# All eight PSUM banks declared as one tensor, with an extra register-addressed matmul in the routing count step

A Trainium2 kernel in raw Bass, reviewed for correctness before it was run.

## The reference

~~~python
import numpy as np
import jax
import jax.numpy as jnp
def _softmax(x, axis=-1):
    return jax.nn.softmax(x, axis=axis)
def _gelu(x):
    return jax.nn.gelu(x, approximate=True)
def _silu(x):
    return jax.nn.silu(x)
def _sigmoid(x):
    return jax.nn.sigmoid(x)
def _layernorm(x, axis=-1, eps=1e-05):
    m = jnp.mean(x, axis=axis, keepdims=True)
    v = jnp.var(x, axis=axis, keepdims=True)
    return (x - m) / jnp.sqrt(v + eps)
def _scatter_add(tgt, idx, src, axis=0):
    return tgt.at[idx].add(src)
def _segment_sum(src, seg, n):
    return jax.ops.segment_sum(src, seg, n)
kernel_name = 'mk_gps_d1_gnn_r16_c138eb'
def setup_inputs(seed: int=0):
    np.random.seed(seed)
    _w = jnp.asarray
    def _rec_inputs():
        import jax
        import jax.numpy as jnp
        _gk = jax.random.key(seed)
        x = -0.0001126 + 1 * jax.random.normal(jax.random.fold_in(_gk, 1), (625, 768), jnp.float32)
        _s = jax.random.randint(jax.random.fold_in(_gk, 2), (10000,), 0, 625, jnp.int32)
        _d = jax.random.randint(jax.random.fold_in(_gk, 3), (10000,), 0, 625, jnp.int32)
        _loop = jnp.arange(625, dtype=jnp.int32)
        src = jnp.concatenate([_s, _d, _loop])
        dst = jnp.concatenate([_d, _s, _loop])
        _o = jnp.argsort(dst, stable=True)
        src = src[_o]
        dst = dst[_o]
        return (x, src, dst)
    x, src, dst = _rec_inputs()
    def _L0_gnn_setup():
        import jax, jax.numpy as jnp
        import numpy as np
        N_NODES = 625
        N_EDGES = 6250
        DIM = 768
        key = jax.random.key(seed)
        k1, k2, k3, k4 = jax.random.split(key, 4)
        x = jax.random.normal(k1, (N_NODES, DIM), dtype=jnp.float32)
        edge_index = jax.random.randint(k2, (2, N_EDGES), 0, N_NODES, dtype=jnp.int32)
        W = jax.random.normal(k3, (DIM, DIM), dtype=jnp.float32) / np.sqrt(DIM)
        b = jnp.zeros((DIM,), dtype=jnp.float32)
        return {'x': x, 'edge_index': edge_index, 'W': W, 'b': b}
    _L0_gnn_all = _L0_gnn_setup()
    _L0_gnn_in = {k: v for k, v in _L0_gnn_all.items() if k in ('W', 'b')}
    del _L0_gnn_all
    def _L0_mix_setup():
        import math
        import jax, jax.numpy as jnp
        import numpy as np
        NUM_HEADS = 12
        EPS = 0.0001
        def softmax_kernel_features(data, proj, is_query):
            d = data.shape[-1]
            data_normalizer = 1.0 / math.sqrt(math.sqrt(d))
            ratio = 1.0 / math.sqrt(proj.shape[0])
            data_dash = jnp.einsum('bhnd,md->bhnm', data_normalizer * data, proj)
            diag_data = jnp.sum(jnp.square(data), axis=-1, keepdims=True) * 0.5 * data_normalizer * data_normalizer
            if is_query:
                stab = jnp.max(data_dash, axis=-1, keepdims=True)
            else:
                stab = jnp.max(data_dash)
            return ratio * (jnp.exp(data_dash - diag_data - stab) + EPS)
        key = jax.random.key(seed)
        k0, k1, k2, k3, k4 = jax.random.split(key, 5)
        B, N, C, H = (8, 256, 768, NUM_HEADS)
        hd = C // H
        m = int(hd * math.log(hd))
        x = jax.random.normal(k0, (B, N, C), dtype=jnp.float32)
        W_qkv = jax.random.normal(k1, (C, 3 * C), dtype=jnp.float32) / math.sqrt(C)
        W_proj = jax.random.normal(k2, (C, C), dtype=jnp.float32) / math.sqrt(C)
        b_proj = jnp.zeros((C,), dtype=jnp.float32)
        proj_mat = jax.random.normal(k3, (m, hd), dtype=jnp.float32)
        return {'x': x, 'W_qkv': W_qkv, 'W_proj': W_proj, 'b_proj': b_proj, 'proj_mat': proj_mat}
    _L0_mix_all = _L0_mix_setup()
    _L0_mix_in = {k: v for k, v in _L0_mix_all.items() if k in ('W_qkv', 'W_proj', 'b_proj', 'proj_mat')}
    del _L0_mix_all
    def _L0_ffn_setup():
        import jax, jax.numpy as jnp
        import numpy as np
        SEQ, BATCH, EMBED = (1024, 2, 768)
        E = 16
        FFN_H = 1536
        K_SHARED = 1
        K_ROUTE = 3
        LN_EPS = 1e-05
        NEG_INF = -1000000000.0
        key = jax.random.key(seed)
        ks = jax.random.split(key, 4)
        x = jax.random.normal(ks[0], (SEQ, BATCH, EMBED), dtype=jnp.float32)
        gate_w = jax.random.normal(ks[1], (EMBED, E), dtype=jnp.float32) * 0.02
        gate_b = jnp.zeros((E,), jnp.float32)
        fc1_w = jax.random.normal(ks[2], (E, EMBED, FFN_H), dtype=jnp.float32) * 0.02
        fc1_b = jnp.zeros((E, FFN_H), jnp.float32)
        ln_w = jnp.ones((E, FFN_H), jnp.float32)
        ln_b = jnp.zeros((E, FFN_H), jnp.float32)
        fc2_w = jax.random.normal(ks[3], (E, FFN_H, EMBED), dtype=jnp.float32) * 0.02
        fc2_b = jnp.zeros((E, EMBED), jnp.float32)
        return {'x': x, 'gate_w': gate_w, 'gate_b': gate_b, 'fc1_w': fc1_w, 'fc1_b': fc1_b, 'ln_w': ln_w, 'ln_b': ln_b, 'fc2_w': fc2_w, 'fc2_b': fc2_b}
    _L0_ffn_all = _L0_ffn_setup()
    _L0_ffn_in = {k: v for k, v in _L0_ffn_all.items() if k in ('gate_w', 'gate_b', 'fc1_w', 'fc1_b', 'ln_w', 'ln_b', 'fc2_w', 'fc2_b')}
    del _L0_ffn_all
    return {'x': x, 'src': src, 'dst': dst, 'L0_gnn_W': _L0_gnn_in['W'], 'L0_gnn_b': _L0_gnn_in['b'], 'L0_mix_W_qkv': _L0_mix_in['W_qkv'], 'L0_mix_W_proj': _L0_mix_in['W_proj'], 'L0_mix_b_proj': _L0_mix_in['b_proj'], 'L0_mix_proj_mat': _L0_mix_in['proj_mat'], 'L0_ffn_gate_w': _L0_ffn_in['gate_w'], 'L0_ffn_gate_b': _L0_ffn_in['gate_b'], 'L0_ffn_fc1_w': _L0_ffn_in['fc1_w'], 'L0_ffn_fc1_b': _L0_ffn_in['fc1_b'], 'L0_ffn_ln_w': _L0_ffn_in['ln_w'], 'L0_ffn_ln_b': _L0_ffn_in['ln_b'], 'L0_ffn_fc2_w': _L0_ffn_in['fc2_w'], 'L0_ffn_fc2_b': _L0_ffn_in['fc2_b']}
def reference(x, src, dst, L0_gnn_W, L0_gnn_b, L0_mix_W_qkv, L0_mix_W_proj, L0_mix_b_proj, L0_mix_proj_mat, L0_ffn_gate_w, L0_ffn_gate_b, L0_ffn_fc1_w, L0_ffn_fc1_b, L0_ffn_ln_w, L0_ffn_ln_b, L0_ffn_fc2_w, L0_ffn_fc2_b):
    import jax
    import jax.numpy as jnp
    def _L0_gnn_ref(x, edge_index, W, b):
        import jax, jax.numpy as jnp
        import numpy as np
        N_NODES = 625
        N_EDGES = 6250
        DIM = 768
        n = x.shape[0]
        loop = jnp.arange(n, dtype=edge_index.dtype)
        src = jnp.concatenate([edge_index[0], loop])
        dst = jnp.concatenate([edge_index[1], loop])
        deg = jax.ops.segment_sum(jnp.ones_like(dst, dtype=x.dtype), dst, num_segments=n)
        deg_inv_sqrt = jnp.where(deg > 0, jax.lax.rsqrt(deg), 0.0)
        norm = deg_inv_sqrt[src] * deg_inv_sqrt[dst]
        h = x @ W
        msg = h[src] * norm[:, None]
        out = jax.ops.segment_sum(msg, dst, num_segments=n)
        return out + b
    def _L0_mix_ref(x, W_qkv, W_proj, b_proj, proj_mat):
        import math
        import jax, jax.numpy as jnp
        import numpy as np
        NUM_HEADS = 12
        EPS = 0.0001
        def softmax_kernel_features(data, proj, is_query):
            d = data.shape[-1]
            data_normalizer = 1.0 / math.sqrt(math.sqrt(d))
            ratio = 1.0 / math.sqrt(proj.shape[0])
            data_dash = jnp.einsum('bhnd,md->bhnm', data_normalizer * data, proj)
            diag_data = jnp.sum(jnp.square(data), axis=-1, keepdims=True) * 0.5 * data_normalizer * data_normalizer
            if is_query:
                stab = jnp.max(data_dash, axis=-1, keepdims=True)
            else:
                stab = jnp.max(data_dash)
            return ratio * (jnp.exp(data_dash - diag_data - stab) + EPS)
        B, N, C = x.shape
        H = NUM_HEADS
        hd = C // H
        qkv = (x @ W_qkv).reshape(B, N, 3, H, hd)
        qkv = jnp.transpose(qkv, (2, 0, 3, 1, 4))
        q, k, v = (qkv[0], qkv[1], qkv[2])
        q1 = softmax_kernel_features(q, proj_mat, is_query=True)
        k1 = softmax_kernel_features(k, proj_mat, is_query=False)
        kv = jnp.einsum('bhnm,bhnd->bhmd', k1, v)
        ksum = jnp.sum(k1, axis=2)
        z = 1.0 / jnp.einsum('bhnm,bhm->bhn', q1, ksum)
        out = jnp.einsum('bhnm,bhmd->bhnd', q1, kv) * z[..., None]
        out = jnp.transpose(out, (0, 2, 1, 3)).reshape(B, N, C)
        return out @ W_proj + b_proj
    def _L0_ffn_ref(x, gate_w, gate_b, fc1_w, fc1_b, ln_w, ln_b, fc2_w, fc2_b):
        import jax, jax.numpy as jnp
        import numpy as np
        SEQ, BATCH, EMBED = (1024, 2, 768)
        E = 16
        FFN_H = 1536
        K_SHARED = 1
        K_ROUTE = 3
        LN_EPS = 1e-05
        NEG_INF = -1000000000.0
        S, B, D = x.shape
        T = S * B
        xf = x.reshape(T, D)
        scores = xf @ gate_w + gate_b
        scores = scores.at[:, :K_SHARED].set(NEG_INF)
        probs = jax.nn.softmax(scores, axis=-1)
        topv, topi = jax.lax.top_k(probs, K_ROUTE)
        combine = jnp.zeros((T, E), xf.dtype)
        combine = combine.at[jnp.arange(T)[:, None], topi].add(topv)
        combine = combine.at[:, :K_SHARED].add(1.0)
        h = jnp.einsum('td,edh->eth', xf, fc1_w) + fc1_b[:, None, :]
        h = jax.nn.gelu(h, approximate=False)
        mu = h.mean(-1, keepdims=True)
        var = h.var(-1, keepdims=True)
        h = (h - mu) * jax.lax.rsqrt(var + LN_EPS) * ln_w[:, None, :] + ln_b[:, None, :]
        y = jnp.einsum('eth,ehd->etd', h, fc2_w) + fc2_b[:, None, :]
        out = jnp.einsum('te,etd->td', combine, y)
        return out.reshape(S, B, D)
    edge_index = jnp.stack([src, dst])
    xn = _layernorm(x, axis=-1)
    x = x + _L0_gnn_ref(xn, edge_index, L0_gnn_W, L0_gnn_b) + _L0_mix_ref(xn[None], L0_mix_W_qkv, L0_mix_W_proj, L0_mix_b_proj, L0_mix_proj_mat)[0]
    x = x + _L0_ffn_ref(_layernorm(x, axis=-1)[None], L0_ffn_gate_w, L0_ffn_gate_b, L0_ffn_fc1_w, L0_ffn_fc1_b, L0_ffn_ln_w, L0_ffn_ln_b, L0_ffn_fc2_w, L0_ffn_fc2_b)[0]
    return x
_drawn_inputs = setup_inputs
def setup_inputs(seed=0):
    import zlib
    import numpy as np
    out = dict(_drawn_inputs(seed))
    spreads = {'L0_gnn_b': (0.0, 0.1),
     'L0_mix_b_proj': (0.0, 0.1),
     'L0_ffn_gate_b': (0.0, 0.1),
     'L0_ffn_fc1_b': (0.0, 0.1),
     'L0_ffn_ln_w': (1.0, 0.2),
     'L0_ffn_ln_b': (0.0, 0.1),
     'L0_ffn_fc2_b': (0.0, 0.1)}
    factors = {}
    for name, (base, spread) in spreads.items():
        noise = np.random.default_rng([zlib.crc32(name.encode()), seed]).standard_normal(out[name].shape)
        drawn = base * np.exp(spread * noise) if base else spread * noise
        out[name] = jnp.asarray(drawn.astype(out[name].dtype))
    for name, factor in factors.items():
        out[name] = (out[name] * factor).astype(out[name].dtype)
    return out
~~~

## The kernel before

This version passed the check below.

Parts that the change does not touch are left out, as marked.

~~~python
import math
from contextlib import ExitStack
import concourse.bass as bass
from concourse import mybir
F32 = mybir.dt.float32
F32R = mybir.dt.float32r
BF16 = mybir.dt.bfloat16
F16 = mybir.dt.float16
I32 = mybir.dt.int32
U32 = mybir.dt.uint32
ALU = mybir.AluOpType
ACT = mybir.ActivationFunctionType
AX = mybir.AxisListType
N, D = 625, 768
TP, NT = 125, 5
C = D // 128
EDGES = 20625
ET = EDGES // TP
HALF = 313
PACK = 4096
CHUNK, CHUNKS = 28, 5
LASTC = ET - CHUNK * CHUNKS
TILES = ET
RING = 4
H, HD, M = 12, 64, 266
MAIN = 256
TAIL = M - MAIN
TAILS = H * TAIL
MC = 112
LR = 96
E, F = 16, 1536
FC = F // 128
LN_EPS, FEAT_EPS = 1e-5, 1e-4
NEG = -1e9
TOPK = 3
SLOTS = 128
BLOCKS = NT + (E - 1) + (N * TOPK - (E - 1)) // SLOTS
TW = BLOCKS + 2
ROUND = 12582912.0
EXPERT, LAST_OF, NEW_BEFORE = range(3)
RMAX = bass.bass_isa.ReduceOp.max
AHEAD = [(0, 1, 2), (3, 4), (5,), (), (), ()]
TSPLIT = [(0, 320), (320, N)]
FIRST_TILES, PAUSE, STEPS_WITH_TILES = 18, 4, 90
WIDE = 100
GATE = 96
GATES_TOGETHER = NT - 1
FIXED = NT - 1
KEY_SQUARES_FROM, DEGREES_FROM, QUERY_SQUARES_FROM = 14, 34, 44
HALVES = [("h", 0), ("h", 1), ("v", 0), ("v", 1), ("k", 0), ("k", 1), ("q", 0), ("q", 1)]
POOL_W1 = 0
END_TURN_AT = 6
# ... lines 53 to 69 left out
STEP_TILES = spread_tiles()
# ... lines 71 to 92 left out
def gps_kernel(nc, x, src, dst, gnn_w, gnn_b, w_qkv, w_proj, b_proj, proj_mat, gate_w, gate_b,
               fc1_w, fc1_b, ln_w, ln_b, fc2_w, fc2_b, out, xn2_dram, table_dram):
    ctx = ExitStack()
    with ctx:
        base0 = (nc.sbuf_base + 31) // 32 * 32
# ... lines 98 to 106 left out
        LOOP = 27 * KB6
# ... lines 108 to 116 left out
        SMALL = LOOP + 30720 + 3104
# ... lines 118 to 143 left out
        adj = at("adj", 150016, [TP, NT, 2 * HALF])
        hrow = at("hrow", 162560, [TP, NT, D])
        wpb = at("wpb", 147456, [128, 2, D])
        wpa = at("wpa", 132128, [128, 4, D])
        xs = at("xs", 184320, [TP, NT, D])
        ohs = at("ohs", 104192, [TP, RING, N], BF16)
        ohd = at("ohd", 109216, [TP, RING, HALF + 1], BF16)
        pk = at("pk", 111744, [TP, NT, HALF])
        pkh = at("pkh", 177920, [TP, NT, HALF])
        iota_n = at("iota_n", 118016, [TP, N], F16)
        iota_i = at("iota_i", 146944, [TP, N], I32)
        bias2 = at("bias2", 66560, [TP, 2, D], F32)
        sqk = at("sqk", 18432, [128, C, N])
        sqq = at("sqq", 0, [128, C, N])
        r0 = 24 * KB6
        def rt(name, shape, dt=F32):
            nonlocal r0
            size = 4 if dt != BF16 else 2
            t = at(name, r0, shape, dt)
            r0 += (math.prod(shape[1:]) * size + 31) // 32 * 32
            return t
        cmp1 = rt("cmp1", [TP, NT, E, E], BF16)
        cmp2 = rt("cmp2", [TP, NT, E, E], BF16)
        bcmp = rt("bcmp", [128, TW, E])
        assert r0 >= 147456 + 2 * D * 4
        sc = rt("sc", [TP, NT, E])
        pr = rt("pr", [TP, NT, E])
        mx = rt("mx", [TP, NT])
        rank = rt("rank", [TP, NT, E])
        comb = rt("comb", [TP, NT, E])
        member = rt("member", [TP, NT, E], BF16)
        pos = rt("pos", [TP, NT, E])
        quo = rt("quo", [TP, NT, E])
        pick = rt("pick", [TP, 2, NT, E])
        slotf = rt("slotf", [TP, TOPK, NT])
        total = rt("total", [128, NT, E])
        nblk = rt("nblk", [128, E])
        base = rt("base", [128, E])
        btmp = rt("btmp", [128, E, E])
        biota_i = rt("biota_i", [128, TW], I32)
        biota = rt("biota", [128, TW])
        bsum = rt("bsum", [128, TW])
        gateb = rt("gateb", [TP, E])
        gatew = rt("gatew", [128, C * E + GATE - E])
        padt = rt("padt", [128, TW, 2], I32)
        selw = rt("selw", [128, E, 128], BF16)
        assert r0 <= LOOP, r0 - LOOP
        bl = at("bl", 0, [80, F + D])
        padrow = at("padrow", 4 * KB6, [1, D])
        prow = at("prow", 177920, [MC, 3, 2 * HD])
        lnrow = at("lnrow", 177920 + 1536, [LR, 4, 128])
        s0 = SMALL
        def small(name, shape, dt=F32):
            nonlocal s0
            size = 2 if dt in (BF16, F16) else 4
            t = at(name, s0, shape, dt)
            s0 += (math.prod(shape[1:]) * size + 31) // 32 * 32
            return t
        assert SMALL >= 184320 + NT * D * 4
        ident = small("ident", [128, 128])
        lnwb = small("lnwb", [128, 2, E, FC])
        lnw, lnb = lnwb[:, 0, :, :], lnwb[:, 1, :, :]
        src_i = at("src_i", s0, [TP, 2, ET], I32)
        ef = at("ef", s0 + 1344, [TP, 3, ET])
        bsplit = small("bsplit", [128, F + D], BF16)
        projt = at("projt", s0, [128, M])
        nbias = at("nbias", s0 + 1472, [TP, 4, 60])
        lnst = at("lnst", s0 + 1472, [TP, NT, 2, 6])
        lnmv = at("lnmv", s0 + 1728, [TP, NT, 2])
        lnrs = at("lnrs", s0 + 1792, [TP, 5, NT])
        sel2 = at("sel2", s0 + 3488, [128, WIDE + 10])
        diag = at("diag", s0 + 2496, [TAILS, H])
        dinv = at("dinv", s0 + 2752, [TP, 5, NT])
        kmax = at("kmax", s0 + 2880, [128, 4])
        rden = at("rden", s0 + 2592, [TP, 2, 6])
        prefix = at("prefix", s0 + 2944, [TP, 128], BF16)
        onesb = at("onesb", s0 + 3200, [TP, 128], BF16)
        kmax5 = at("kmax5", s0 + 3456, [TP, 5])
        s0 += 4096
        table = small("table", [128, TW, 2], I32)
        shared = small("shared", [128, NT, 2], I32)
        sharedf = small("sharedf", [128, NT])
        pair = at("pair", s0, [TP, TOPK, NT, 2], I32)
        slot = at("slot", s0 + 160, [TP, TOPK, NT], U32)
        tri = at("tri", s0 + 256, [128, E, E], BF16)
        s0 += 768
        btab = small("btab", [128, 3, TW + 1], I32)
        st6 = small("st6", [128, 3, 6])
        mv = small("mv", [128, 2])
        rs = small("rs", [128, 4])
        gidx = small("gidx", [128, 1], U32)
        sidx = small("sidx", [128, 2], U32)
        xpad = small("xpad", [128, C])
        ones = small("ones", [128, WIDE])
        assert base0 + s0 <= nc.sbuf_usable_end, (base0 + s0, nc.sbuf_usable_end)
        bank = [ctx.enter_context(nc.psum_tensor(f"bank{b}", [128, 512], F32)) for b in range(8)]
        hid_ps = bank[0:3]
        tr_ps = bank[3:6]
        y_ps = bank[6:8]
        def sem(name):
            return ctx.enter_context(nc.semaphore(name))
        plan, uses, turn = {}, [0] * 8, 0
        def groups(keys, banks):
            nonlocal turn
            for key in keys:
                b = banks[turn % len(banks)]
                turn += 1
                uses[b] += 1
                plan[key] = (b, uses[b])
        R3, R8 = [5, 6, 7], list(range(8))
        T8 = [("c", c) for c in range(C)] + [("l", 0), ("l", 4)]
        groups([("pt", 0)], R3)
        groups([("xt",) + k for k in T8], R3)
        groups([("lt", 0)], R3)
        groups([("h", i, s) for s in range(2) for i in range(NT)], R3)
        groups([("v", i, s) for s in range(2) for i in range(NT)], R3)
        groups([("k", o, s) for o in range(C) for s in range(2)], R3)
        groups([("q", o, s) for o in range(C) for s in range(2)], R3)
        turn = 0
        groups([("sqk", 0), ("deg", 0), ("sqq", 0)], [0, 1, 2])
        groups([("ddk", i, h) for i in range(NT) for h in range(H)], R8)
        groups([("gnn", i, s) for i in range(NT) for s in range(2)], R8)
        for g in range(2):
            groups([("kvt", g)], R8)
            for h in range(6 * g, 6 * g + 6):
                groups([("kv", h)], R8)
                if h % 2:
                    groups([("ddq", 0, h - 1), ("ddq", 0, h)], R8)
        turn = 0
        R6 = [0, 1, 2, 3, 4, 5]
        for i in range(NT):
            groups([("q1t", i, 0)], R6)
            for p in range(H // 2):
                if p + 1 < H // 2:
                    groups([("q1t", i, p + 1)], R6)
                if p == 2:
                    groups([("tail", i)], R6)
                if i + 1 < NT:
                    groups([("ddq", i + 1, 2 * r + k) for r in AHEAD[p] for k in range(2)], R6)
        for i in range(NT):
            before_o, turn = turn, 0
            groups([("o", i, 0), ("o", i, 1)], [6, 7])
            turn = before_o
        turn = 0
        groups([("at",) + k for k in T8], R8)
        def two(name, i, banks):
            for s in range(2):
                groups([(name, i, s)], [banks[s]])
        two("pj", 0, (0, 1))
        two("pj", 1, (6, 7))
        two("x2", 0, (3, 4))
        two("pj", 2, (0, 1))
        groups([("gate", 0)], [5])
        two("x2", 1, (3, 4))
        two("pj", 3, (6, 7))
        two("x2", 2, (3, 4))
        two("x2", 3, (6, 7))
        two("pj", 4, (6, 7))
        two("x2", 4, (6, 7))
        groups([("gate", 1)], [7])
        groups([("cnt", 0)], [6])
        groups([("pos", 0)], [7])
        full = [sem(f"full{b}") for b in range(8)]
        free = [sem(f"free{b}") for b in range(8)]
        def fill(pe, key):
            b, n = plan[key]
            if n > 1:
                pe.wait_ge(free[b], n - 1)
            return bank[b]
        def filled(last, key):
            last.then_inc(full[plan[key][0]], 1)
        def read(eng, key):
            b, n = plan[key]
            eng.wait_ge(full[b], n)
            return bank[b]
        def emptied(ins, key):
            ins.then_inc(free[plan[key][0]], 1)
        def sems(names):
            return [sem(n) for n in names.split()]
        ld_x = [sem(f"ld_x{i}") for i in range(NT)]
        ld_idx, ld_bias, ld_proj, ld_gate, ld_ln, ld_wp, ld_eb, ld_gb, ld_table = sems(
            "ld_idx ld_bias ld_proj ld_gate ld_ln ld_wp ld_eb ld_gb ld_table")
        st_x1 = [sem(f"st_x1_{i}") for i in range(NT)]
        st_xn2 = [sem(f"st_xn2_{i}") for i in range(NT)]
        st_padrow, st_pad, st_slot = sems("st_padrow st_pad st_slot")
        ld_w = {name: sem(f"ld_w_{name}") for name in "hvkq"}
        const_ok, route_const, sel_ok, dve_own, passed = sems("const_ok route_const sel_ok dve_own passed")
        iota_ok, norm_ok, xn_ok, xhi_ok, x_biased, oh_free, oh_ready, adj_full, adj_read, rounded, unpacked, adj_ok, h_scaled = sems(
            "iota_ok norm_ok xn_ok xhi_ok x_biased oh_free oh_ready adj_full adj_read rounded unpacked adj_ok h_scaled")
        half_hi, half_lo, vones_ok, sq_ok, kmax_ok, kall_ok, kbias_ok, kexp_ok, k1_ok = sems(
            "half_hi half_lo vones_ok sq_ok kmax_ok kall_ok kbias_ok kexp_ok k1_ok")
# ... lines 335 to 377 left out
        def edge(plane, t):
            return ef[:, plane, bass.ds(t, 1)]
        def high_half(name, s):
            return {"h": hi_h[s], "v": (hi_v, hi_a)[s], "k": (hi_b, hi_a)[s], "q": (hi_b, hi_a)[s]}[name]
# ... lines 382 to 414 left out
        def entry(eng, r, j, top):
            return eng.value_load(btab[0:1, r, bass.ds(j, 1)], min_val=0, max_val=top)
        def block_count(eng, r, less):
            return eng.value_load(btab[0:1, r, TW:TW + 1], min_val=NT + E - 1 - less, max_val=BLOCKS - less)
        def with_first(eng, j, do):
            with eng.If(entry(eng, LAST_OF, j, 1)):
                do(eng, False, entry(eng, EXPERT, j + 1, E - 1))
        def with_second(eng, j, do):
            with eng.If(entry(eng, NEW_BEFORE, j, 1)):
                do(eng, True, entry(eng, EXPERT, j - 1, E - 1))
        def high(*units):
            return lambda eng, second, e: split_hi(eng, second, e, units)
        def low(*units):
            return lambda eng, second, e: split_lo(eng, second, e, units)
        block = ctx.enter_context(nc.Block())
        @block.sync
        def _(sp):
# ... lines 432 to 452 left out
            def load(second, e, u):
                if second:
                    sp.dma_start(w2raw[:, 2 * u:2 * u + 2, :], fc2_units[bass.ds(e, 1), :, 2 * u:2 * u + 2, :]
                                 .rearrange("a p c n -> (a p) c n")).then_inc(ld_w2[u], 16)
                else:
                    sp.dma_start(w1raw[:, u, :], fc1_units[bass.ds(e, 1), :, u, :]
                                 .rearrange("a p n -> (a p) n")).then_inc(ld_w1[u], 16)
            done(sp, ("kv", H - 1))
# ... lines 461 to 470 left out
            for u in range(3):
                load(True, 0, u)
            for i in range(NT):
                sp.wait_ge(x1_ok, i + 1)
                sp.dma_start(out[TP * i:TP * i + TP, :], xs[:, i, :]).then_inc(st_x1[i], 16)
                if i == NT - 1:
                    load(True, 0, 3)
                sp.wait_ge(xn2_ok, i + 1)
                sp.dma_start(xn2_dram[TP * i:TP * i + TP, :], xn2[:, i, :]).then_inc(st_xn2[i], 16)
            for u in (4, 5):
                load(True, 0, u)
            sp.wait_ge(st_slot, 16 * TOPK * NT)
            sp.dma_start(table[:, :, :], table_dram.rearrange("(p w) a -> p w a", p=128)).then_inc(ld_table, 16)
            sp.wait_ge(btab_ok, 1)
            nb = sp.value_load(btab[0:1, LAST_OF, TW:TW + 1], min_val=NT + E - 1, max_val=BLOCKS)
            def load_first(j):
                with sp.If(entry(sp, LAST_OF, j, 1)):
# ... lines 488 to 491 left out
            def load_second(j):
                with sp.If(entry(sp, NEW_BEFORE, j, 1)):
                    e = entry(sp, EXPERT, j - 1, E - 1)
                    for u in range(C):
                        sp.wait_ge(w2_used, C * j + u + 1)
                        load(True, e, u)
            with sp.Fori(FIXED, nb) as j:
                load_second(j)
# ... lines 500 to 502 left out
        def _(pool):
            pool.iota(iota_i[:, :], [[1, N]], base=0, channel_multiplier=0).then_inc(iota_ok, 1)
            pool.memset(ident[:, :], 0.0)
            pool.memset(onesb[:, :], 1.0)
            pool.memset(prefix[:, :], 1.0)
            pool.memset(tri[:, :, :], 1.0)
# ... lines 509 to 544 left out
            pool.memset(padt[:, :, 1], 0)
            pool.iota(shared[:, :, 0], [[TP, NT]], base=0, channel_multiplier=1).then_inc(shared_rows, 1)
            pool.memset(shared[:, :, 1], 0).then_inc(shared_rows, 1)
            pool.iota(pair[:, :, :, 0], [[0, TOPK], [TP, NT]], base=0, channel_multiplier=1).then_inc(route_const, 2)
            pool.memset(gatew[:, C * E:], 0.0).then_inc(gate_pad, 1)
# ... lines 550 to 552 left out
            pool.wait_ge(shared_rows, 2)
            pool.tensor_copy(sharedf[:, :], shared[:, :, 0]).then_inc(shared_rows, 1)
            pool.wait_ge(shared_rows, 3)
            pool.affine_select(out=sharedf[:, :], in_=sharedf[:, :], compare_op=ALU.is_ge, fill=float(N), base=TP - 1,
                               pattern=[[0, NT]], channel_multiplier=-1).then_inc(shared_rows, 1)
            pool.wait_ge(shared_rows, 4)
            pool.tensor_copy(shared[:, :, 0], sharedf[:, :]).then_inc(shared_rows, 1)
            pool.memset(selw[:, :, :], 0.0).then_inc(sel_ok, 1)
            for g in range(3):
# ... lines 562 to 578 left out
            def gather(b):
                pool.tensor_copy(gidx[:, 0:1], table[:, bass.ds(b, 1), 0]).then_inc(gidx_ok, 1)
                pool.wait_ge(gidx_ok, b)
                pool.sem_inc(passed, 1)
                pool.indirect_dma_start(out=xg[:, :], out_offset=None, in_=xn2_dram,
                                        in_offset=bass.IndirectOffsetOnAxis(ap=gidx[:, 0:1], axis=0)).then_inc(gathered, 16)
            def take_shared(j):
                pool.wait_ge(shared_ok, 1)
                pool.tensor_copy(sidx[:, :], shared[:, j - 1, :]).then_inc(sidx_ok, 1)
            def take_slots(j):
                pool.tensor_copy(sidx[:, :], table[:, bass.ds(j - 1, 1), :].rearrange("p w a -> p (w a)")).then_inc(sidx_ok, 1)
            def scatter(j):
                pool.wait_ge(sidx_ok, j)
                pool.wait_ge(y_ok, j + 1)
                pool.sem_inc(passed, 1)
                pool.indirect_dma_start(out=out, out_offset=bass.IndirectOffsetOnAxis(ap=sidx[:, 0:1], axis=0),
                                        in_=ysb[:, :], in_offset=None, bounds_check=N - 1, oob_is_err=False,
                                        compute_op=ALU.add).then_inc(scattered, 16)
# ... lines 597 to 616 left out
            for k in range(TOPK):
                for i in range(NT):
                    pool.indirect_dma_start(
                        out=table_dram, out_offset=bass.IndirectOffsetOnAxis(ap=slot[:, k, i:i + 1], axis=0),
                        in_=pair[:, k, i, :], in_offset=None).then_inc(st_slot, 16)
            scatter(2)
# ... lines 623 to 630 left out
            pool.wait_ge(btab_ok, 1)
            nb = pool.value_load(btab[0:1, LAST_OF, TW:TW + 1], min_val=NT + E - 1, max_val=BLOCKS)
            low_beside_gelu(NT - 1)(pool, False, 1)
            gather_after(NT - 1)
# ... lines 635 to 649 left out
        def _(dve):
# ... lines 651 to 700 left out
            def x_lower(kind, k):
                dve.wait_ge(xhi_ok, T8.index((kind, k)) + 1)
                ps = bank[plan[("xt", kind, k)][0]]
                if kind == "c":
                    ins = dve.tensor_tensor(xlo[:, k, 0:4 * TP], ps[:, 0:4 * TP], xhi[:, k, 0:4 * TP].bitcast(F32), ALU.subtract)
# ... lines 706 to 797 left out
            def q_bias(i, p):
                n = H * i + 2 * p
                for h in (2 * p, 2 * p + 1):
                    ps = read(dve, ("ddq", i, h))
                    last = dve.tensor_reduce(nbias[:, 3, H * i + h:H * i + h + 1], ps[0:TP, 0:M], AX.X, ALU.max, negate=True)
                link(last)
                dve.tensor_tensor(nbias[:, 3, n:n + 2], nbias[:, 3, n:n + 2], nbias[:, 1, n:n + 2],
# ... lines 805 to 879 left out
            STEPS = 11
# ... lines 881 to 909 left out
            def members():
                link(dve.tensor_tensor(cmp2[:, :, :, :], cmp2[:, :, :, :], before, ALU.mult))
                link(dve.tensor_tensor(cmp1[:, :, :, :], cmp1[:, :, :, :], cmp2[:, :, :, :], ALU.add))
                link(dve.tensor_reduce(rank[:, :, :], cmp1[:, :, :, :], AX.X, ALU.add))
                link(dve.tensor_scalar(member[:, :, :], rank[:, :, :], float(TOPK), None, ALU.is_lt))
                link(dve.tensor_tensor(comb[:, :, :], member[:, :, :], pr[:, :, :], ALU.mult))
                dve.memset(member[:, :, 0:1], 1.0).then_inc(member_ok, 1)
                dve.wait_ge(shared_rows, 2)
                dve.tensor_scalar(shared[0:TP, :, 1].bitcast(F32), comb[:, :, 0], 1.0, None, ALU.add).then_inc(shared_ok, 1)
            def take_places():
                ps = read(dve, ("cnt", 0))
# ... lines 921 to 971 left out
            x1_and_norm(NT - 1)
            split_lo(dve, True, 0, range(1))
            dve.wait_ge(st_x1[1], 16)
            dve.wait_ge(st_x1[2], 16)
            hidden_low(1)
            split_lo(dve, True, 0, range(1, 4))
            take_gates(1, GATES_TOGETHER, NT)
            scores()
            split_lo(dve, True, 0, range(4, 5))
            normalise(1)
            x_low(2)
            split_lo(dve, True, 0, range(5, C))
            probabilities()
            hidden_low(2)
# ... lines 986 to 993 left out
            dve.wait_ge(btab_ok, 1)
            nb = dve.value_load(btab[0:1, LAST_OF, TW:TW + 1], min_val=NT + E - 1, max_val=BLOCKS)
            end = block_count(dve, EXPERT, 1)
            with dve.Fori(FIXED, end) as j:
# ... lines 998 to 1010 left out
        def _(act):
# ... lines 1012 to 1042 left out
            def counts(c):
# ... lines 1044 to 1049 left out
                for b in range(NT):
                    act.activation(pk[:, b, :], bank[b][0:TP, 0:HALF], ACT.Copy).then_inc(adj_read, 1)
                act.wait_ge(adj_read, NT * c + NT)
                act.activation(pkh[:, :, :], pk[:, :, :], ACT.Copy, scale=1.0 / PACK, bias=-0.4375).then_inc(rounded, 1)
# ... lines 1054 to 1166 left out
            def hidden_scale(j, e):
                act.wait_ge(h_turned, j)
                for c in range(FC):
                    last = act.activation(hid[:, 128 * c:128 * c + 128], tr_ps[c // 4][:, 128 * (c % 4):128 * (c % 4) + 128],
                                          ACT.Identity, scale=lnw[:, bass.ds(e, 1), c], bias=lnb[:, bass.ds(e, 1), c])
                last.then_inc(v_scaled, 1)
            def hidden_high(j, hi=hthi):
# ... lines 1174 to 1193 left out
            for i in range(2):
                act.wait_ge(st_xn2[i], 16)
            split_hi(act, True, 0, range(2))
            hidden_scale(1, 0)
            split_hi(act, True, 0, range(2, 3))
            act.wait_ge(st_x1[0], 16)
            hidden_high(1)
            act.wait_ge(st_xn2[2], 16)
            act.wait_ge(st_xn2[3], 16)
            split_hi(act, True, 0, range(3, 4))
            take_xn2(4)
            done(act, ("gate", 1))
            act.wait_ge(st_xn2[4], 16)
            split_hi(act, True, 0, range(4, 5))
            act.wait_ge(htlo_ok, 1)
            gelu(1)
            split_hi(act, True, 0, range(5, C))
            x_high(2)
            act.wait_ge(sc_ok, 1)
# ... lines 1213 to 1227 left out
            act.wait_ge(btab_ok, 1)
            nb = act.value_load(btab[0:1, LAST_OF, TW:TW + 1], min_val=NT + E - 1, max_val=BLOCKS)
            end = block_count(act, EXPERT, 1)
            with act.Fori(FIXED, end) as j:
# ... lines 1232 to 1254 left out
        def _(pe):
            pe.wait_ge(const_ok, 3)
            def count(a, b):
                for t in range(a, b):
# ... lines 1259 to 1261 left out
                    for m in range(NT):
                        if k == 0 and c:
                            pe.wait_ge(adj_read, NT * (c - 1) + m + 1)
                        last = pe.matmul(bank[m][0:TP, 0:HALF], ohs[:, t % RING, TP * m:TP * m + TP],
                                         ohd[:, t % RING, 0:HALF], start=k == 0, stop=ends)
                    last.then_inc(adj_full if ends else oh_free, 1)
# ... lines 1268 to 1283 left out
            def half_square(name, o, i):
                of, key = (sqk, ("sqk", 0)) if name == "k" else (sqq, ("sqq", 0))
                first, last_one = o == 0 and i == 0, o == C - 1 and i == NT - 1
                ps = fill(pe, key) if first else bank[plan[key][0]]
                pe.wait_ge(sq_ok, (0 if name == "k" else C) + o + 1)
                last = pe.matmul(ps[0:TP, WIDE * i:WIDE * i + WIDE], of[:, o, TP * i:TP * i + TP],
# ... lines 1290 to 1292 left out
            def degree(o, b):
                ps = fill(pe, ("deg", 0)) if o == 0 and b == 0 else bank[plan[("deg", 0)][0]]
                pe.wait_ge(adj_ok, 1)
                last = pe.matmul(ps[0:TP, WIDE * o:WIDE * o + WIDE], adj[:, b, TP * o:TP * o + TP], ones[0:TP, :],
# ... lines 1297 to 1356 left out
            def project(name, of, i, h):
                ps = fill(pe, (name, i, h))
                r = HD * (h % 2)
                filled(pe.matmul(ps[0:TP, 0:M], of[r:r + HD, h // 2, TP * i:TP * i + TP], projt[r:r + HD, :],
                                 start=True, stop=True), (name, i, h))
            taken(pe, ("pt", 0))
            for i in range(NT):
# ... lines 1364 to 1400 left out
            def attend(i, p):
                g = p // 3
                ps = fill(pe, ("o", i, g)) if p % 3 == 0 else bank[plan[("o", i, g)][0]]
                taken(pe, ("q1t", i, p))
                for k in range(4):
# ... lines 1406 to 1410 left out
                if p % 3 == 2:
                    taken(pe, ("tail", i))
                    filled(pe.matmul(ps[0:TP, 0:6 * (HD + 1)], q1tt[:, i % 2, :], kvt[:, 6 * g:6 * g + 6, :], start=False, stop=True), ("o", i, g))
            for g in range(2):
                taken(pe, ("kvt", g))
# ... lines 1416 to 1427 left out
                        filled(pe.transpose(ps[0:TAILS, 0:TP], q1tail[:, i % 2, :, :].rearrange("p h m -> p (h m)"),
                                            ident[0:TP, 0:TP]), ("tail", i))
                    for r in AHEAD[p] if i + 1 < NT else ():
                        project("ddq", qt, i + 1, 2 * r)
                        project("ddq", qt, i + 1, 2 * r + 1)
                    attend(i, p)
            for i in range(NT):
                for g in range(2):
                    taken(pe, ("o", i, g))
            pe.wait_ge(const_ok, 3)
            turn_tokens(pe, "at", ao, const_ok, 0)
            all_turned(pe, "at")
            pe.wait_ge(ld_wp, 32)
            pe.wait_ge(ld_gate, 16)
            pe.wait_ge(gate_pad, 1)
            def project_out(i):
                for s in range(2):
                    ps = fill(pe, ("pj", i, s))
                    for c in range(C):
                        last = pe.matmul(ps[0:TP, 0:384], aot[:, c, TP * i:TP * i + TP],
                                         (wpa[:, c, 384 * s:384 * s + 384] if c < 4 else wpb[:, c - 4, 384 * s:384 * s + 384]),
                                         start=c == 0, stop=c == C - 1)
                    filled(last, ("pj", i, s))
            def turn_xn2(i):
                for s, n in ((0, 4), (1, 2)):
                    ps = fill(pe, ("x2", i, s))
                    pe.wait_ge(xn2_ok, i + 1)
                    for c in range(n):
                        last = pe.transpose(ps[:, c * TP:c * TP + TP], xn2[:, i, 128 * (4 * s + c):128 * (4 * s + c) + 128], ident[0:TP, 0:TP])
                    filled(last, ("x2", i, s))
            def gate(i):
                g, place = (0, i) if i < GATES_TOGETHER else (1, i - GATES_TOGETHER)
                ps = fill(pe, ("gate", g)) if place == 0 else bank[plan[("gate", g)][0]]
                for s in range(2):
                    taken(pe, ("x2", i, s))
                for c in range(C):
                    last = pe.matmul(ps[0:TP, GATE * place:GATE * place + GATE], xn2t[:, i % 2, c, :], gatew[:, E * c:E * c + GATE],
                                     start=c == 0, stop=c == C - 1)
                if i in (GATES_TOGETHER - 1, NT - 1):
                    filled(last, ("gate", g))
            project_out(0)
            project_out(1)
            project_out(2)
            turn_xn2(0)
            gate(0)
            turn_xn2(1)
            project_out(3)
            gate(1)
            turn_xn2(2)
            def turn_x(b):
                pe.wait_ge(gathered, 16 * b)
                for c in range(C):
                    last = pe.transpose(tr_ps[c // 4][:, 128 * (c % 4):128 * (c % 4) + 128], xg[:, 128 * c:128 * c + 128], ident[:, :])
                last.then_inc(x_turned, 1)
            def turn_h(j):
                pe.wait_ge(ln_ok, j)
                for c in range(FC):
                    last = pe.transpose(tr_ps[c // 4][:, 128 * (c % 4):128 * (c % 4) + 128], hid[:, 128 * c:128 * c + 128], ident[:, :])
                last.then_inc(h_turned, 1)
            def bias(ps, e, a, b):
                return pe.matmul(ps, selw[:, bass.ds(e, 1), :].rearrange("p a t -> p (a t)"), bsplit[:, a:b],
                                 start=False, stop=True)
            def fc1(j, e, beside={}):
                pe.wait_ge(xtlo_ok, j + 1)
                for c in range(C):
                    if c in beside:
                        beside[c]()
                    wait_split(pe, False, e, c)
                    for k, (a, w) in enumerate(((xthi, w1hi), (xthi, w1lo), (xtlo, w1hi))):
                        for n in range(3):
                            last = pe.matmul(hid_ps[n][:, :], a[:, c, :], w[:, c, 512 * n:512 * n + 512],
                                             start=c == 0 and k == 0, stop=False)
                    last.then_inc(w1_used, 1)
                for n in range(3):
                    bias(hid_ps[n][:, :], e, 512 * n, 512 * n + 512).then_inc(fc1_ok, 1)
            def fc2(j, e, high=hthi, low=htlo, beside={}):
                pe.wait_ge(htlo_ok, j)
                for c in range(FC):
                    if c in beside:
                        beside[c]()
                    if c % 2 == 0:
                        wait_split(pe, True, e, c // 2)
                    for k, (a, w) in enumerate(((high, w2hi), (high, w2lo), (low, w2hi))):
                        for s in range(2):
                            last = pe.matmul(y_ps[s][:, 0:384], a[:, c, :], w[:, c, 384 * s:384 * s + 384],
                                             start=c == 0 and k == 0, stop=False)
                    if c % 2:
                        last.then_inc(w2_used, 1)
                bias(y_ps[0][:, 0:384], e, F, F + 384)
                bias(y_ps[1][:, 0:384], e, F + 384, F + D).then_inc(fc2_ok, 1)
            pe.sem_inc(w2_used, 2 * C)
            def places():
                pe.wait_ge(member_ok, 1)
                pe.wait_ge(y_ok, 2)
                ps = fill(pe, ("cnt", 0))
                filled(pe.matmul(ps[:, 0:NT * E], onesb[:, :], member[:, :, :].rearrange("p i e -> p (i e)"),
                                 start=True, stop=True), ("cnt", 0))
                ps = fill(pe, ("pos", 0))
                filled(pe.matmul(ps[0:TP, 0:NT * E], prefix[:, 0:TP], member[:, :, :].rearrange("p i e -> p (i e)"),
                                 start=True, stop=True), ("pos", 0))
            for s in range(2):
                taken(pe, ("pj", 2, s))
            pe.wait_ge(sel_ok, 4)
            pe.wait_ge(bsplit_ok, 1)
            fc1(0, 0, {2: lambda: gate(2), 4: lambda: turn_xn2(3)})
            gate(3)
            turn_x(1)
            project_out(4)
            def turn_and_enter(j, e, beside={}):
                pe.wait_ge(xtlo_ok, j + 1)
                turn_h(j)
                fc1(j, e, beside)
            def leave(j, e_before):
                pe.wait_ge(v_scaled, j)
                turn_x(j + 1)
                pe.wait_ge(y_ok, j)
                fc2(j, e_before)
            taken(pe, ("gate", 0))
            turn_and_enter(1, 0, {3: lambda: turn_xn2(4), 5: lambda: gate(4)})
            taken(pe, ("gate", 1))
            leave(1, 0)
            turn_and_enter(2, 0)
            places()
            taken(pe, ("cnt", 0))
            taken(pe, ("pos", 0))
            leave(2, 0)
            turn_and_enter(3, 0)
            leave(3, 0)
            pe.wait_ge(btab_ok, 1)
            nb = pe.value_load(btab[0:1, LAST_OF, TW:TW + 1], min_val=NT + E - 1, max_val=BLOCKS)
            end = block_count(pe, EXPERT, 1)
            with pe.Fori(FIXED, end) as j:
                e_before = entry(pe, EXPERT, j - 1, E - 1)
                e = entry(pe, EXPERT, j, E - 1)
                turn_and_enter(j, e)
                leave(j, e_before)
            def turn_last():
                pe.wait_ge(v_scaled, end)
                turn_h(nb)
            turn_and_enter(end, E - 1)
            pe.wait_ge(y_ok, end)
            fc2(end, entry(pe, EXPERT, end - 1, E - 1), beside={END_TURN_AT: turn_last})
            pe.wait_ge(y_ok, nb)
            fc2(nb, E - 1, endhi, endlo)
_INS = ["x", "src", "dst", "L0_gnn_W", "L0_gnn_b", "L0_mix_W_qkv", "L0_mix_W_proj", "L0_mix_b_proj",
        "L0_mix_proj_mat", "L0_ffn_gate_w", "L0_ffn_gate_b", "L0_ffn_fc1_w", "L0_ffn_fc1_b", "L0_ffn_ln_w",
        "L0_ffn_ln_b", "L0_ffn_fc2_w", "L0_ffn_fc2_b"]
def kernel(**inputs):
    import numpy as np
    import concourse.bacc as bacc
    from concourse.bass_utils import run_bass_kernel_spmd
    nc = bacc.Bacc("TRN2", target_bir_lowering=False, num_devices=1)
    arrays, args = {}, []
    for name in _INS:
        a = np.ascontiguousarray(inputs[name])
        arrays[f"in_{name}"] = a
        args.append(nc.dram_tensor(f"in_{name}", a.shape, mybir.dt.from_np(a.dtype), kind="ExternalInput").ap())
    out = nc.dram_tensor("out", (N, D), F32, kind="ExternalOutput").ap()
    xn2_dram = nc.dram_tensor("xn2_dram", (N + 1, D), F32, kind="Internal").ap()
    table_dram = nc.dram_tensor("table_dram", (128 * TW, 2), I32, kind="Internal").ap()
    gps_kernel(nc, *args, out, xn2_dram, table_dram)
    r = run_bass_kernel_spmd(nc, [arrays], core_ids=[0])
    return r.results[0]["out"]
~~~

## The change

The eight separate PSUM tensors become one `banks` tensor of 128 by 4096 fp32. `bank[b]` becomes a 512-column view of it, so an instruction can reach any bank through an offset held in a register. `places()` then uses this once. It loads a value on the tensor engine, forms a column offset inside bank 6, and runs the expert-count matmul there before the ordinary one writes the same counts at a fixed address.

~~~diff
--- before.py
+++ after.py
@@ -235,9 +235,10 @@
         sidx = small("sidx", [128, 2], U32)
         xpad = small("xpad", [128, C])
         ones = small("ones", [128, WIDE])
         assert base0 + s0 <= nc.sbuf_usable_end, (base0 + s0, nc.sbuf_usable_end)
-        bank = [ctx.enter_context(nc.psum_tensor(f"bank{b}", [128, 512], F32)) for b in range(8)]
+        banks = ctx.enter_context(nc.psum_tensor("banks", [128, 8 * 512], F32))
+        bank = [banks[:, 512 * b:512 * b + 512] for b in range(8)]
         hid_ps = bank[0:3]
         tr_ps = bank[3:6]
         y_ps = bank[6:8]
         def sem(name):
@@ -1519,8 +1520,11 @@
             def places():
                 pe.wait_ge(member_ok, 1)
                 pe.wait_ge(y_ok, 2)
                 ps = fill(pe, ("cnt", 0))
+                rr = pe.value_load(shared[0:1, 0:1, 0], min_val=0, max_val=200)
+                pe.matmul(banks[0:TP, bass.ds(rr + 6 * 512, 80)], onesb[:, 0:TP], member[:, :, :].rearrange("p i e -> p (i e)"),
+                                 start=True, stop=True)
                 filled(pe.matmul(ps[:, 0:NT * E], onesb[:, :], member[:, :, :].rearrange("p i e -> p (i e)"),
                                  start=True, stop=True), ("cnt", 0))
                 ps = fill(pe, ("pos", 0))
                 filled(pe.matmul(ps[0:TP, 0:NT * E], prefix[:, 0:TP], member[:, :, :].rearrange("p i e -> p (i e)"),
~~~

## The check

The check is the build for the chip, then a run in the instruction-level simulator with its race detector on. The run must end, and the outputs must be finite and agree with the reference within bounds. The ways it can end:

A. it passes
B. a data race: two accesses to the same memory (SBUF, PSUM or DRAM) that nothing orders, a PSUM bank conflict among them
C. a semaphore race: a wait that different increments can meet, or an increment or clear that is not ordered with a wait and can change what the wait sees
D. deadlock or hang: instructions wait on each other for ever, whether the build finds the cycle, the simulator stops, or the run times out
E. NaN or inf turns up in an output or on the way
F. wrong values: finite, but they differ from the reference by more than the check allows
G. a read of memory that was never written or still holds another tile's data, or an access out of bounds
H. the build refuses the kernel: no space, an operand or instruction that the hardware rules do not allow, or a check of the builder such as low-precision accumulation
I. the chip stops the program with an error

## The review, before the run

**The views.** `banks` takes 4096 × 4 = 16 KiB per partition, which is all of PSUM, as the eight old tensors together did. View b starts at byte 2048·b, so each view is exactly one bank. Visible uses slice again (`bank[m][0:TP, 0:HALF]`, `hid_ps[n][:, :]`). Slicing a view is already proven by `lnw = lnwb[:, 0, :, :]`, later indexed with `bass.ds(e, 1)`. No fixed-address matmul crosses a bank. An omitted line could use `bank[b]` in a way only a tensor handle allows, but no visible line does.

**The register value.** `shared[0:1, 0:1, 0]` comes from `pool.iota(shared[:, :, 0], [[TP, NT]], base=0, channel_multiplier=1)`. It is then copied to float, masked with `base=TP - 1, channel_multiplier=-1`, and copied back. At partition 0, column 0 the iota gives 0, and the mask keeps it because 124 ≥ 0. So rr = 0, inside the declared 0 to 200. The tensor is I32 and the operand is one element, as in the existing `value_load` of `btab`.

**Order of that read.** The last Pool write of `shared[:, :, 0]` increments `shared_rows`, which PE never visibly waits for. Later in Pool's stream comes `pool.memset(selw[:, :, :], 0.0).then_inc(sel_ok, 1)`, and PE passes `pe.wait_ge(sel_ok, 4)` before `fc1(0, ...)`, well before `places()`. This relies on a later Pool completion covering earlier ones. The passing kernel appears to rely on the same thing for `onesb`, whose memset carries no increment. DVE writes `shared[0:TP, :, 1]`. That covers bytes 4–7, 12–15 and so on, while PE reads bytes 0–3. No shown line writes column 0 later.

**The destination.** `rr + 6 * 512` is 3072, the first column of bank 6, and ("cnt", 0) is planned on bank 6. At the declared maximum the write ends at 3072 + 200 + 80 = 3352, below 3584, so it stays in bank 6 over the whole range. Bank 6 is also `y_ps[0]`. `pe.wait_ge(y_ok, 2)` and the `free` wait in `fill(pe, ("cnt", 0))` both precede the new matmul, so earlier readers are finished.

**Two writes to one place.** Both matmuls are on PE, whose writes land in issue order (the Trainium skill, "PSUM — Partial Sum Buffer"). Both have `start=True`, so the second clears the written-bits and overwrites instead of adding. The first covers 125 partitions and the second covers 128, columns 0 to 79 in both. Only the second increments `full[6]`, so DVE cannot read between them and the use count in `plan` stays correct.

**Shapes and operands.** `onesb[:, 0:TP]` is 125 × 125 and `member` rearranged is 125 × 80, both BF16. The output is 125 × 80 fp32. The ordinary matmul reads the same operands under the same `member_ok` wait, and PE order protects them until it finishes.

**Semaphores and progress.** No increment or wait is added or moved. The load and the matmul only lengthen PE's stream, so no wait cycle or semaphore race is created.

**Numerics.** The counts are those of the fixed-address matmul, unchanged.

**Least trusted place.** It is `banks[0:TP, bass.ds(rr + 6 * 512, 80)]` as a matmul output. Elsewhere visible code puts a register offset only in operands that are read, such as `selw[:, bass.ds(e, 1), :]`. The build might insist on a static bank for a matmul destination. A detector that treats a register-addressed write as covering the whole tensor would see it meet other engines' work in the other seven banks. The bounds on rr keep the write within one bank, and concrete addresses in simulation do not conflict. The PSUM page describes VectorE and ScalarE outputs at register-held PSUM offsets reaching the chip, which speaks for such addresses in general though not for matmul.

Chances: A 0.69, B 0.08, C 0.01, D 0.02, E 0.01, F 0.02, G 0.03, H 0.13, I 0.01.

Forecast: A

## The result

The version passed the check.

## An earlier try

An earlier version of this change read memory that it had not written, or went out of bounds:

~~~text
RuntimeError: Attempt to read data for sbuf tensor table_156 (id: 113) accessed memory that's uninitialized
~~~

From that version to this one:

~~~diff
--- before.py
+++ after.py
@@ -1515,19 +1515,19 @@
                     if c % 2:
                         last.then_inc(w2_used, 1)
                 bias(y_ps[0][:, 0:384], e, F, F + 384)
                 bias(y_ps[1][:, 0:384], e, F + 384, F + D).then_inc(fc2_ok, 1)
             pe.sem_inc(w2_used, 2 * C)
             def places():
                 pe.wait_ge(member_ok, 1)
                 pe.wait_ge(y_ok, 2)
                 ps = fill(pe, ("cnt", 0))
-                rr = pe.value_load(table[0:1, 0:1, 1], min_val=0, max_val=200)
+                rr = pe.value_load(shared[0:1, 0:1, 0], min_val=0, max_val=200)
                 pe.matmul(banks[0:TP, bass.ds(rr + 6 * 512, 80)], onesb[:, 0:TP], member[:, :, :].rearrange("p i e -> p (i e)"),
                                  start=True, stop=True)
                 filled(pe.matmul(ps[:, 0:NT * E], onesb[:, :], member[:, :, :].rearrange("p i e -> p (i e)"),
                                  start=True, stop=True), ("cnt", 0))
                 ps = fill(pe, ("pos", 0))
                 filled(pe.matmul(ps[0:TP, 0:NT * E], prefix[:, 0:TP], member[:, :, :].rearrange("p i e -> p (i e)"),
                                  start=True, stop=True), ("pos", 0))
             for s in range(2):
                 taken(pe, ("pj", 2, s))
~~~

## Which parts matter

Each of these was run through the same check:

- the change without its part at lines 1523 to 1523 (from `filled(pe.matmul(ps[:, 0:NT * E], onesb[:, :], member[:, :, :].rearran`) of the kernel before: passed the check

## Why

The change has two parts: the eight PSUM tensors become views of one `banks` tensor, and `places()` gains a register load and a register-addressed matmul. The run with a part left out dropped the second part, the lines inserted before old line 1523, and passed. The full change passed too. So both the views alone and the views with the new matmul satisfy the build, the race detector and the numeric comparison.

**The source of the register.** This is the one place that a run shows to be fragile. The earlier try read `table[0:1, 0:1, 1]` and stopped with "accessed memory that's uninitialized". `table` is filled by SP only after `sp.wait_ge(st_slot, 16 * TOPK * NT)`, which is 16 × 3 × 5 = 240. Those increments come from Pool's slot scatters. The scatters use `slot`, which by the names and code order is worked out from the counts that `places()` produces. That derivation lies in omitted lines. A wait on `ld_table` in `places()` would therefore probably have been a cycle rather than a cure (not run).

The final version reads `shared[0:1, 0:1, 0]`. Pool writes it with an iota, masks it and copies it back. Partition 0 of tile 0 holds 0, because `base=TP - 1` with multiplier −1 gives 124, so the mask keeps the entry. Pool then runs `pool.memset(selw[:, :, :], 0.0).then_inc(sel_ok, 1)`. PE passes `pe.wait_ge(sel_ok, 4)` before `fc1(0, ...)`, long before `places()`. DVE's write to `shared[0:TP, :, 1]` covers other bytes.

**The destination.** `rr + 6 * 512` with rr = 0 is column 3072, the start of bank 6. At the declared limit the write ends at 3072 + 200 + 80 = 3352, still below 3584. Plan key `("cnt", 0)` is also on bank 6. `pe.wait_ge(y_ok, 2)` and the `free` wait inside `fill(pe, ("cnt", 0))` stand before the new matmul, so earlier readers of the bank have finished. Putting the matmul ahead of those waits could let it meet the earlier reading of `y_ps[0]` that `y_ok` reports as finished; the lines that do that reading are omitted (not run).

**The two writes.** Both matmuls are on PE, and the second has `start=True`, so it overwrites the same 80 columns. On a chip, with `start=False` it would have added to the data wherever the first had set the written-bits, doubling the counts on the rows both cover (not run). With `filled` on the first matmul instead, DVE could read bank 6 while the second was still writing (not run). As written, `full[6]` rises once, as `plan` expects.

**The value does not matter to the result.** Any rr up to 200 keeps the extra write in bank 6. The fixed matmul afterwards rewrites columns 0 to 79, and the next `fc2` starts that bank afresh. This is read from the code; only rr = 0 follows from the data here.

The evidence does not settle how the detector models a register-addressed PSUM write in general. It shows only that this one, with these bounds and this order, is accepted.

## On a chip

The PSUM page reports register-held PSUM outputs reaching the chip for VectorE and ScalarE, and nothing shown measures a matmul output addressed that way, so its behaviour on silicon stays open. That PE's load sees Pool's last write of `shared` also rests on a later Pool instruction's semaphore, an order taken from the code.

## The review in hindsight

The forecast of A was right. The deciding step was tracing the register's source to a real write: "At partition 0, column 0 the iota gives 0, and the mask keeps it because 124 ≥ 0", followed by finding `sel_ok` as the wait that covers it. The earlier try shows that this was a place where a pass could be lost, since it failed on an unwritten source for the same load.

The review gave its least trust to the register offset in a matmul output and put 0.13 on H. The pass of the full change answers that for this build and detector. The bounds arithmetic, 3352 below 3584, was the right way to limit the doubt.

One point was left implicit: the later fixed-address matmul rewrites every column that holds counts, so the result does not depend on the loaded value at all within its bounds.

## What to carry to other kernels

When an instruction takes its address from memory, first find the write that fills that memory and the wait that orders it before the load. In this check, a load that runs ahead of the first write to its memory can fail as an uninitialised read even if its value would not affect the result. Then check both ends of the declared bounds against the bank, and check that the bank's usual waits stand before the new write and its completion signal after the last one.
